# A change to a kernel

A Trainium2 kernel in raw Bass. Each change is traced through the code before it is run; then its result is given, and at the end why.

## The inputs

From the reference program:

~~~python
kernel_name = 'mk_decoder_preln_d1_seqx_r4_f9e012'
~~~

The reference program's inputs, by name, type and shape:

~~~text
x: float32 [1, 2048, 256]
ctx_1024: float32 [1, 1601, 256]
mask_BxSxS2_bf1: bool [1, 2048, 1601]
L0_attn_Wq: float32 [256, 256]
L0_attn_bq: float32 [256]
L0_attn_Wv: float32 [256, 256]
L0_attn_bv: float32 [256]
L0_attn_anomaly_matrix: float32 [256, 256]
L0_xattn_Wq: float32 [256, 256]
L0_xattn_Wkv: float32 [256, 512]
L0_xattn_Wo: float32 [256, 256]
L0_ffn_W1: float32 [4, 256, 1024]
L0_ffn_b1: float32 [4, 1024]
L0_ffn_W2: float32 [4, 1024, 256]
L0_ffn_b2: float32 [4, 256]
L0_ffn_Wg: float32 [256, 4]
L0_ffn_bg: float32 [4]
~~~

## The kernel

This version passes the check below. Parts that the changes do not touch are left out, as marked.

~~~python
from contextlib import ExitStack
import numpy as np
import concourse.bass as bass
from concourse import mybir
ALU = mybir.AluOpType
ACT = mybir.ActivationFunctionType
AX = mybir.AxisListType
F32 = mybir.dt.float32
F32R = mybir.dt.float32r
F16 = mybir.dt.float16
BF16 = mybir.dt.bfloat16
U8 = mybir.dt.uint8
I32 = mybir.dt.int32
U32 = mybir.dt.uint32
P = 128
N = 2048
D = 256
C = D // P
T = N // P
M = 1601
H = 4
HD = D // H
KB = 402
MP = 4 * KB
MC = -(-M // P)
MLAST = M - (MC - 1) * P
NB = N // 512
E = 4
DF = 1024
FC = DF // P
EPS = 1e-5
PAD_BIAS = -3.38e38
MAX_CAP = 3.0e38
MASKED = 3.4e38
REGION = N + P
SPARE = E * REGION
REC = D + 4
BLOCKS = T + E - 1
XROWS = SPARE + E * P
V_TOP = 4096.0
SELF_TOP = 16384.0
P_TOP = 16384.0
XHALF = 2 * 512
RING = 4
NOBODY = 65536.0
WE = 2 * C * DF
NG = -(-MC // 4)
XG = [range(4 * g, min(4 * g + 4, MC)) for g in range(NG)]
BANKS = {("x", 2, 2): 0, ("x", 2, 3): 1, ("xn",): 2, ("x", 3, 0): 0, ("xq",): 2, ("qs",): 2,
# ... lines 50 to 53 left out
def stage_of(use):
    if use[0] in ("s", "sum"):
        return 0
    if use[0] in ("xn", "xq", "qs") or (use[0] == "x" and (use[1] < 2 or use[1:] in ((2, 0), (2, 1)))):
        return 1
    return 2
def build(nc, io):
    with ExitStack() as ctx:
        emit(nc, io, ctx)
def emit(nc, io, ctx):
    def sb(name, shape, dt, on=None):
        return (on or ctx).enter_context(nc.sbuf_tensor(name, shape, dt))
    def sem(name):
        return ctx.enter_context(nc.semaphore(name))
    u_dram = nc.dram_tensor("u_dram", [T, P, 2 * C, P], F32, kind="Internal").ap()
    rows_dram = nc.dram_tensor("rows_dram", [XROWS, REC], F32, kind="Internal").ap()
    w1_dram = nc.dram_tensor("w1_dram", [2, T, P, 512], F32, kind="Internal").ap()
    w2_dram = nc.dram_tensor("w2_dram", [2, T, P, 512], F32, kind="Internal").ap()
    scores = ctx.enter_context(nc.psum_tensor("scores", [P, 4, 512], F32))
    flip = ctx.enter_context(nc.psum_tensor("flip", [P, 3, 512], F32))
    self_out = flip[:, 2, :]
    cross_out = ctx.enter_context(nc.psum_tensor("cross_out", [P, 512], F32))
    ident = sb("ident", [P, P], F32)
# ... lines 77 to 96 left out
    over = sb("over", [P, E, T], F32)
# ... lines 98 to 120 left out
    exp_self = sb("exp_self", [P, N], F32, keep)
    ps_self = sb("ps_self", [P, 4, 2, 512], F16, keep)
    constants_set = sem("constants_set")
    x_rows_loaded = [sem(f"x_rows_loaded{g}") for g in range(4)]
    biases_loaded = sem("biases_loaded")
    pro = ExitStack()
    w_raw = sb("w_raw", [P, 3, C, D], F32, pro)
    w_self = sb("w_self", [P, 3, 2, C, D], F32R, pro)
    x_all = sb("x_all", [P, T, D], F32, pro)
    mixed = sb("mixed", [P, 2, 2, C, D], F32R, pro)
    mixed_bias = sb("mixed_bias", [P, 2, C], F32, pro)
    bv_parts = sb("bv_parts", [1, 2, D], F32R, pro)
    one_row = sb("one_row", [1, P], F32R, pro)
    u_out = sb("u_out", [P, 4, 2 * C, P], F32R, pro)
    v_tmp = sb("v_tmp", [P, 2, D], F32, pro)
    v_bound = sb("v_bound", [P, 6], F32, pro)
    bound16 = sb("bound16", [P, 1], BF16, pro)
    stats_pro = sb("stats_pro", [P, T, 6], F32, pro)
    mv_pro = sb("mv_pro", [P, T, 2], F32, pro)
    var_eps = sb("var_eps", [P, T], F32, pro)
    rstd_pro = sb("rstd_pro", [P, T], F32, pro)
# ... lines 142 to 145 left out
    bq_col = sb("bq_col", [P, C], F32, pro)
    bv_row = sb("bv_row", [P, D], F32, pro)
    pro.close()
    keys_cross = sb("keys_cross", [P, 2, H, MP], F32R, keep)
    vals_cross = sb("vals_cross", [P, MC, H, 2, HD], F16, keep)
    pro2 = ExitStack()
    w2_raw = sb("w2_raw", [P, 4, C, D], F32, pro2)
    wk_dup = sb("wk_dup", [P, 2, C, H, 2, HD], F32R, pro2)
    wv_cross = sb("wv_cross", [P, 2, C, D], F32R, pro2)
    ctx_raw = sb("ctx_raw", [P, C, KB], F32, pro2)
    ctx_t = sb("ctx_t", [P, 2, C, MP], F32R, pro2)
    v_f32 = sb("v_f32", [P, MC, D], F32, pro2)
    v_max = sb("v_max", [P, 2, 4], F32, pro2)
    v_top = sb("v_top", [P, 2], F32, pro2)
    pro2.close()
    loop = ExitStack()
# ... lines 162 to 219 left out
    mixed_lo = sem("mixed_lo")
    bias_mixed = sem("bias_mixed")
    mixed_bias_set = sem("mixed_bias_set")
    pro_u_ready = sem("pro_u_ready")
    u_hi_ready = sem("u_hi_ready")
    u_lo_ready = sem("u_lo_ready")
    u_stored = sem("u_stored")
    pro_v_ready = sem("pro_v_ready")
    bv_hi = sem("bv_hi")
    bv_parts_set = sem("bv_parts_set")
    pro_v_hi = sem("pro_v_hi")
    bound_step = sem("bound_step")
    bound_summed = sem("bound_summed")
    bound_rooted = sem("bound_rooted")
    self_scale_step = sem("self_scale_step")
    pro_v_lo = sem("pro_v_lo")
    prologue_done = sem("prologue_done")
    cross_w_loaded = sem("cross_w_loaded")
    cross_w_hi = sem("cross_w_hi")
    cross_w_lo = sem("cross_w_lo")
    ctx_loaded = sem("ctx_loaded")
    ctx_hi = sem("ctx_hi")
    ctx_lo = sem("ctx_lo")
    cross_k_ready = sem("cross_k_ready")
    cross_k_hi = sem("cross_k_hi")
    cross_k_lo = sem("cross_k_lo")
    cross_v_ready = sem("cross_v_ready")
# ... lines 247 to 352 left out
    def bank(use):
        return BANKS[use]
    GROUPS = N // 512
    def value_chunks(n):
        return range(MC * n // (2 * H), MC * (n + 1) // (2 * H))
    block = ctx.enter_context(nc.Block())
    CONSTANTS = 15
    MIDDLE = 5
    def run_pipeline(eng, body, tiles=1):
        for j in (0, 1, 2):
            body(j, j)
        with eng.Fori(3, T - tiles, tiles) as j:
            for n in range(tiles):
                body(j + n, MIDDLE)
        for j in (T - 1, T, T + 1):
            body(j, j)
    def run_blocks(eng, body):
        for b in range(RING + 1):
            body(b, b)
        with eng.Fori(RING + 1, BLOCKS - 1 - RING, RING) as b:
            for n in range(RING):
                body(b + n, RING + 1 + n)
        for b in (BLOCKS - 2, BLOCKS - 1, BLOCKS):
            body(b, b)
    @block.sync
    def _(sp):
        x_rows = io["x"].rearrange("(t p) d -> p t d", p=P)
        sp.dma_start(x_all[:, 0:4, :], x_rows[:, 0:4, :]).then_inc(x_rows_loaded[0], 16)
        for n, w in enumerate(("WqT", "WvT", "AT")):
            sp.dma_start(w_raw[:, n, :, :], io[w].rearrange("(c p) n -> p c n", p=P)).then_inc(self_w_loaded, 16)
        for g in range(1, 4):
            sp.dma_start(x_all[:, 4 * g:4 * g + 4, :], x_rows[:, 4 * g:4 * g + 4, :]).then_inc(x_rows_loaded[g], 16)
        sp.dma_start(bq_col[:, :], io["bq"].rearrange("(c p) -> p c", p=P), allow_slow_non_contiguous=True).then_inc(biases_loaded, 16)
        sp.dma_start(bv_row[:, :], bass.AP(io["bv"].tensor, 0, [[0, P], [1, D]])).then_inc(biases_loaded, 16)
        sp.dma_start(bg_row[:, :], bass.AP(io["bg"].tensor, 0, [[0, P], [1, E]])).then_inc(biases_loaded, 16)
        sp.dma_start(wg[:, :, :], io["Wg"].rearrange("(c p) e -> p c e", p=P)).then_inc(biases_loaded, 16)
        wkv = io["Wkv"].rearrange("(c p) n -> p c n", p=P)
        sp.dma_start(w2_raw[:, 0, :, :], wkv[:, :, 0:D]).then_inc(cross_w_loaded, 16)
        sp.dma_start(w2_raw[:, 1, :, :], wkv[:, :, D:2 * D]).then_inc(cross_w_loaded, 16)
        sp.dma_start(w2_raw[:, 2, :, :], io["xWq"].rearrange("(c p) n -> p c n", p=P)).then_inc(cross_w_loaded, 16)
        sp.dma_start(w2_raw[:, 3, :, :], io["Wo"].rearrange("(c p) n -> p c n", p=P)).then_inc(cross_w_loaded, 16)
        def store_u(g):
            sp.wait_ge(u_lo_ready, C * (g + 1))
            sp.wait_ge(u_hi_ready, C * (g + 1))
            sp.dma_start(u_dram[4 * g:4 * g + 4].rearrange("t p c s -> p t c s"), u_out[:, :, :, :].bitcast(F32)).then_inc(u_stored, 16)
        ctx_v = io["ctxT"].rearrange("(c p) m -> p c m", p=P)
        for g in range(GROUPS):
            lo, hi = g * KB, min((g + 1) * KB, M)
            if g:
                sp.wait_ge(ctx_lo, g)
            sp.dma_start(ctx_raw[:, :, 0:hi - lo], ctx_v[:, :, lo:hi]).then_inc(ctx_loaded, 16)
            if g:
                store_u(g - 1)
        store_u(GROUPS - 1)
        sp.wait_ge(u_stored, 16 * GROUPS)
        sp.wait_ge(cross_w_lo, 4)
        def loads_a(t):
            sp.dma_start(u_tile[:, :, :].bitcast(F32), u_dram[bass.ds(t, 1), :, :, :].rearrange("a p c s -> p (a c) s")).then_inc(u_loaded, 16)
        def loads_x(t):
            sp.dma_start(x_tile[:, :], io["x"][bass.ds(t * P, P), :]).then_inc(x_loaded, 16)
        def loads_m(t):
            sp.dma_start(mask_tile[:, :], io["mask"][bass.ds(t * P, P), :]).then_inc(mask_loaded, 16)
        w1_pieces = io["W1"].rearrange("e (q r) (s f) -> (e q) (r s) f", q=4, s=2)
        w2_pieces = io["W2"].rearrange("e (q r p) d -> (e q) p r d", q=4, p=P)
        def load_piece(t):
            sp.dma_start(w_piece[:, 0, :].bitcast(F32), w1_pieces[bass.ds(t, 1), :, :].rearrange("a p f -> p (a f)")).then_inc(piece_loaded, 16)
            sp.dma_start(w_piece[:, 1, :].bitcast(F32).rearrange("p (r d) -> p r d", r=2),
                         w2_pieces[bass.ds(t, 1), :, :, :].rearrange("a p r d -> p (a r) d")).then_inc(piece_loaded, 16)
        def keep_piece(t):
            for part, held in ((0, w_high), (1, w_piece)):
                sp.dma_start(w1_dram[part, bass.ds(t, 1), :, :].rearrange("a p f -> p (a f)"), held[:, 0, :].bitcast(F32)).then_inc(piece_kept, 16)
                sp.dma_start(w2_dram[part, bass.ds(t, 1), :, :].rearrange("a p f -> p (a f)"), held[:, 1, :].bitcast(F32)).then_inc(piece_kept, 16)
        regions = rows_dram[0:SPARE, :].rearrange("(e b p) c -> b p e c", e=E, p=P)
        def first_pads():
            sp.dma_start(regions[0, :, :, :], pads[:, :].unsqueeze(1).broadcast_to([P, E, REC])).then_inc(pads_out, 16)
        def pad_block(t):
            sp.wait_ge(pads_out, 16 * t)
            sp.dma_start(regions[bass.ds(t, 1), :, :, :].rearrange("a p e c -> p (a e) c"),
                         pads[:, :].unsqueeze(1).broadcast_to([P, E, REC])).then_inc(pads_out, 16)
# ... lines 432 to 462 left out
        def load_w1(e):
            whole = w1s[:, e * WE:(e + 1) * WE].bitcast(F32).rearrange("p (two c f) -> p two c f", two=2, c=C)
            for part in range(2):
                sp.dma_start(whole[:, part, :, :], w1_parts[part, e, :, :, :].rearrange("c p f -> p c f")).then_inc(w1_loaded, 16)
        def load_w2(e):
            whole = w2s[:, e * WE:(e + 1) * WE].bitcast(F32).rearrange("p (two q f) -> p two q f", two=2, q=4)
            for part in range(2):
                sp.dma_start(whole[:, part, :, :], w2_parts[part, e, :, :, :].rearrange("q p f -> p q f")).then_inc(w2_loaded, 16)
# ... lines 471 to 487 left out
        def load_rows(b, k):
            if k >= 1:
                sp.wait_ge(rows_loaded, 16 * b)
            row = sp.value_load(table[0:1, 0, bass.ds(b, 1)], min_val=0, max_val=XROWS - P)
            sp.dma_start(rows[:, k % RING, :], rows_dram[bass.ds(row, P), :]).then_inc(rows_loaded, 16)
        for b in range(2):
            load_rows(b, b)
        def blocks(b, k):
            if k < BLOCKS - 2:
                if k >= 2:
                    sp.wait_ge(f_base, b - 1)
                    sp.wait_ge(f_who, b - 1)
                load_rows(b + 2, k + 2)
# ... lines 501 to 596 left out
            def norm(b, k):
                pool.wait_ge(f_eps, b + 1)
                pool.tensor_tensor(rs_f[:, 1:2], rs_f[:, 0:1], minus_half[:, 0:1], ALU.pow).then_inc(f_rstd, 1)
                if k >= RING:
                    pool.wait_ge(f_stored, 16 * (b - RING + 1))
                pool.wait_ge(rows_loaded, 16 * (b + 1))
                pool.tensor_copy(who[:, k % RING, :], rows[:, k % RING, D:D + 1]).wait_op(constants_set, CONSTANTS, "sem-ge").then_inc(f_who, 1)
# ... lines 604 to 619 left out
    def _(pe):
        def three(out, lhs, rhs, first=True, last=True):
            n = 0
            for c in range(C):
                for a, b in ((0, 0), (0, 1), (1, 0)):
                    mm = pe.matmul(out, lhs(a, c), rhs(b, c), start=(n == 0 and first), stop=(n == 3 * C - 1 and last))
                    n += 1
            return mm
        def self_u(g):
            for o in range(C):
                if g == 0:
                    pe.wait_ge(mixed_lo, 2)
                pe.wait_ge(pro_xt_lo, C * (g + 1))
                if g:
                    pe.wait_ge(u_lo_ready, C * (g - 1) + o + 1)
                three(scores[:, o, :], lambda a, c: mixed[:, 1, a, c, o * P:(o + 1) * P],
                      lambda b, c: keys_self[:, b, c, g * 512:(g + 1) * 512]).then_inc(pro_u_ready, 1)
        pe.wait_ge(constants_set, CONSTANTS)
        def flip_x_pro(g):
            for c in range(C):
                if g:
                    pe.wait_ge(rows_scaled, 4 * (g + 1))
                    pe.wait_ge(pro_xt_lo, C * (g - 1) + c + 1)
                for n in range(4):
                    if g == 0:
                        pe.wait_ge(rows_scaled, n + 1)
                    tr = pe.transpose(flip[:, c, n * P:(n + 1) * P], x_all[:, 4 * g + n, c * P:(c + 1) * P], ident[:, :])
                tr.then_inc(pro_flipped, 1)
# ... lines 648 to 652 left out
        pe.wait_ge(bound_step, 2)
        pe.matmul(scores[:, 3, 0:1], ones[:, :], bound16[:, :], start=True, stop=True).then_inc(bound_summed, 1)
        flip_x_pro(0)
        pe.wait_ge(biases_loaded, 64)
# ... lines 657 to 664 left out
                       lambda b, c: w_self[:, 0, b, c, :])
        mm.then_inc(mixed_ready, 1)
        def self_v(g):
            for n in range(4):
                if g == 0:
                    pe.wait_ge(self_w_lo, 3)
                    pe.wait_ge(bv_parts_set, 2)
                    pe.wait_ge(bound_step, 3)
                pe.wait_ge(pro_xt_lo, C * (g + 1))
                if g and n % 2 == 0:
                    pe.wait_ge(pro_v_lo, 2 * (g - 1) + n // 2 + 1)
                out = scores[:, 2 + n // 2, (n % 2) * D:(n % 2 + 1) * D]
                for part in range(2):
                    pe.matmul(out, one_row[:, :], bv_parts[:, part, :], start=(part == 0), stop=False)
                three(out, lambda a, c: keys_self[:, a, c, (4 * g + n) * P:(4 * g + n + 1) * P],
                      lambda b, c: w_self[:, 1, b, c, :], first=False).then_inc(pro_v_ready, 1)
        self_v(0)
        pe.wait_ge(mixed_lo, 1)
        for o in range(C):
            mm = three(scores[:, 0, o * D:(o + 1) * D], lambda a, c: mixed[:, 0, a, c, o * P:(o + 1) * P],
# ... lines 685 to 702 left out
        for m in range(MC):
            rows = P if m < MC - 1 else MLAST
            if m == 0:
                pe.wait_ge(cross_w_lo, 2)
            pe.wait_ge(ctx_lo, (m * P + rows - 1) // KB + 1)
            if m >= 2:
                pe.wait_ge(cross_v_copied, m - 1)
            three(flip[0:rows, m % 2, 0:D], lambda a, c: ctx_t[:, a, c, m * P:m * P + rows],
                  lambda b, c: wv_cross[:, b, c, :]).then_inc(cross_v_ready, 1)
        for g in range(4):
            for h in range(H):
                if g:
                    pe.wait_ge(cross_k_lo, H * (g - 1) + h + 1)
                elif h < 2:
                    pe.wait_ge(u_lo_ready, C * GROUPS)
                else:
                    pe.wait_ge(pro_v_lo, 2 * GROUPS)
                three(scores[:, h, 0:KB], lambda a, c: wk_dup[:, a, c, h, :, :],
                      lambda b, c: ctx_t[:, b, c, g * KB:(g + 1) * KB]).then_inc(cross_k_ready, 1)
        pe.wait_ge(cross_k_lo, 4 * H)
        def self_scores(j, k, n):
            if n == 0:
                pe.wait_ge(u_loaded, 16 * (j + 1))
            if k >= 2:
                pe.wait_ge(cross_max_half if n < 2 else cross_max_ready, 4 * (j - 1))
            elif k == 1:
                pe.wait_ge(self_exp, 1 + n // 2)
            three(scores[:, n, :], lambda a, c: u_tile[:, a * C + c, :],
                  lambda b, c: keys_self[:, b, c, n * 512:(n + 1) * 512]).then_inc(scores_ready, 1)
        def self_flip(j, k, g):
            use = ("s", g)
            if g % 2 == 0:
                pe.wait_ge(self_exp, 2 * j + g // 2 + 1)
            for n in range(4):
                m = 4 * g + n
                tr = pe.transpose(flip[:, bank(use), n * P:(n + 1) * P], exp_self[:, m * P:(m + 1) * P], ident[:, :])
            tr.then_inc(self_flipped, 1)
        def self_values(j, k, g):
            pe.wait_ge(self_p_lo, 4 * j + g + 1)
            for n in range(4):
                m = 4 * g + n
                for a, b in ((0, 0), (0, 1), (1, 0)):
                    mm = pe.matmul(self_out[:, 0:D], ps_self[:, g, a, n * P:(n + 1) * P], vals_self[:, m, b, :],
                                   start=(m == 0 and a == 0 and b == 0), stop=(m == T - 1 and a == 1))
            mm.then_inc(self_p_used, 1)
        def cross_scores(j, k, h, half):
            if h == 0 and half == 0:
                pe.wait_ge(qt_ready, j)
            if h == 0 and k < T:
                pe.wait_ge(self_exp, 2 * j + half + 1)
            if h > 0 or k >= T:
                pe.wait_ge(cross_max_ready if half else cross_max_half, 4 * (j - 1) + h)
            for n in (2 * half, 2 * half + 1):
                for part in range(2):
                    mm = pe.matmul(scores[:, n, 0:KB], qt[:, h, :], keys_cross[:, part, h, n * KB:(n + 1) * KB],
                                   start=(part == 0), stop=(part == 1))
            mm.then_inc(cross_scores_ready, 1)
        def cross_flip(j, k, h, g):
            use = ("x", h, g)
            t = j - stage_of(use)
            if g % 2 == 0:
                pe.wait_ge(cross_exp_ready, 8 * t + 2 * h + g // 2 + 1)
            for n, m in enumerate(XG[g]):
                rows = P if m < MC - 1 else MLAST
                tr = pe.transpose(flip[0:rows, bank(use), n * P:(n + 1) * P], exp_cross[:, h % 2, m * P:m * P + rows], ident[:, :])
            tr.then_inc(cross_flipped, 1)
        def cross_values(j, k, h, g):
            t = j - (2 if (h, g) in ((2, 0), (2, 1)) else stage_of(("x", h, g)))
            pe.wait_ge(cross_p_lo, 16 * t + 4 * h + g + 1)
            if h == 0 and g == 0 and k >= 2:
                pe.wait_ge(o_summed, t)
            for n, m in enumerate(XG[g]):
                rows = P if m < MC - 1 else MLAST
                pe.matmul(cross_out[:, h * P:(h + 1) * P], ps_cross[0:rows, g, 0, n * P:(n + 1) * P],
                          vals_cross[0:rows, m, h, :, :], start=(m == 0), stop=False, skip_group_check=True)
                mm = pe.matmul(cross_out[:, h * P:h * P + HD], ps_cross[0:rows, g, 1, n * P:(n + 1) * P],
                               vals_cross[0:rows, m, h, 0, :], start=False, stop=(m == MC - 1), skip_group_check=True)
            mm.then_inc(cross_p_used, 1)
        def small(use, j, k, ready, value, filled, work):
            pe.wait_ge(ready, value)
            work(flip[:, bank(use), :]).then_inc(filled, 1)
        def flip_row(src):
            def work(out):
                for c in range(C):
                    tr = pe.transpose(out[:, c * P:(c + 1) * P], src[:, c * P:(c + 1) * P], ident[:, :])
                return tr
            return work
        def flip_queries(out):
            for h in range(H):
                tr = pe.transpose(out[:, h * P:(h + 1) * P], qs[:, h, :, :].bitcast(F32), ident[:, :])
            return tr
        def gate(out):
            for c in range(C):
                mm = pe.matmul(out[:, 0:E], x3t[:, c, :], wg[:, c, :], start=(c == 0), stop=(c == C - 1))
            return mm
        def rank(out):
            pe.matmul(out[:, 0:E], below[:, :], onehot16[:, :], start=True, stop=True)
            return pe.matmul(out[:, E:2 * E], ones[:, :], onehot16[:, :], start=True, stop=True)
# ... lines 801 to 959 left out
        def warm(count):
            for n in range(count):
                pe.transpose(scores[:, 3, 0:P], ident[:, :], ident[:, :])
# ... lines 963 to 965 left out
        def flip_x(b, k):
            pe.wait_ge(f_xn, b + 1)
            for c in range(C):
                tr = pe.transpose(self_out[:, c * P:(c + 1) * P], xn_f[:, c * P:(c + 1) * P], ident[:, :])
            tr.then_inc(f_x_flipped, 1)
# ... lines 971 to 1006 left out
    def _(act):
        def copy(out, in_, **kw):
            return act.activation(out, in_, ACT.Copy, **kw)
        act.wait_ge(self_w_loaded, 16 * 3)
        copy(w_self[:, 2, 0, :, :], w_raw[:, 2, :, :]).then_inc(self_w_hi, 1)
        act.wait_ge(wq_flipped, 1)
        copy(w_self[:, 0, 0, :, :], scores[:, 0, :].rearrange("p (c n) -> p c n", c=C)).then_inc(self_w_hi, 1)
        copy(w_self[:, 1, 0, :, :], w_raw[:, 1, :, :]).then_inc(self_w_hi, 1)
        def u_hi(g):
            for o in range(C):
                act.wait_ge(pro_u_ready, C * g + o + 1)
                if g:
                    act.wait_ge(u_stored, 16 * g)
                act.wait_ge(mixed_bias_set, 2)
                act.activation(u_out[:, :, o, :], scores[:, o, :].rearrange("p (t s) -> p t s", t=4), ACT.Identity,
                               bias=mixed_bias[:, 1, o:o + 1]).then_inc(u_hi_ready, 1)
        def xt_hi_pro(g):
            for c in range(C):
                act.wait_ge(pro_flipped, C * g + c + 1)
                copy(keys_self[:, 0, c, g * 512:(g + 1) * 512], flip[:, c, :]).then_inc(pro_xt_hi, 1)
        def v_hi(g):
            for n in range(2):
                act.wait_ge(pro_v_ready, 4 * g + 2 * n + 2)
                act.wait_ge(self_scale_step, 2)
                act.activation(vals_self[:, 4 * g + 2 * n:4 * g + 2 * n + 2, 0, :],
                               scores[:, 2 + n, :].rearrange("p (m d) -> p m d", m=2), ACT.Copy,
                               scale=self_scale[:, 0:1]).then_inc(pro_v_hi, 1)
        xt_hi_pro(0)
        act.wait_ge(biases_loaded, 64)
        copy(bv_parts[:, 0, :], bv_row[0:1, :]).then_inc(bv_hi, 1)
        act.wait_ge(mixed_ready, 1)
        copy(mixed[:, 0, 0, :, :], scores[:, 1, :].rearrange("p (c n) -> p c n", c=C)).then_inc(mixed_hi, 1)
        v_hi(0)
        act.wait_ge(mixed_ready, 2)
        copy(mixed[:, 1, 0, :, :], scores[:, 0, :].rearrange("p (c n) -> p c n", c=C), scale=1.0 / 16.0).then_inc(mixed_hi, 1)
        for g in range(GROUPS):
            if g:
# ... lines 1044 to 1047 left out
            if g == 0:
                act.wait_ge(cross_w_loaded, 64)
                for dup in range(2):
                    copy(wk_dup[:, 0, :, :, dup, :], w2_raw[:, 0, :, :].rearrange("p c (h d) -> p c h d", h=H)).then_inc(cross_w_hi, 1)
                for n, w in ((1, wv_cross), (2, wq_cross), (3, wo_cross)):
                    copy(w[:, 0, :, :], w2_raw[:, n, :, :]).then_inc(cross_w_hi, 1)
            act.wait_ge(ctx_loaded, 16 * (g + 1))
            act.wait_ge(v_scale_step, 1)
            copy(ctx_t[:, 0, :, g * KB:min((g + 1) * KB, M)], ctx_raw[:, :, 0:min(KB, M - g * KB)]).then_inc(ctx_hi, 1)
        for m in range(MC):
            rows = P if m < MC - 1 else MLAST
            act.wait_ge(cross_v_ready, m + 1)
            act.wait_ge(v_pool_step, 1)
            copy(v_f32[0:rows, m, :], flip[0:rows, m % 2, 0:D]).then_inc(cross_v_copied, 1)
        act.wait_ge(u_stored, 16 * GROUPS)
        act.wait_ge(u_lo_ready, C * GROUPS)
        act.wait_ge(pro_v_lo, 2 * GROUPS)
        for g in range(4):
            for h in range(H):
                act.wait_ge(cross_k_ready, H * g + h + 1)
                copy(keys_cross[:, 0, h, g * KB:(g + 1) * KB], scores[:, h, 0:KB]).then_inc(cross_k_hi, 1)
                if g >= 2:
                    for m in value_chunks(H * (g - 2) + h):
                        act.wait_ge(v_scale_step, 4)
                        act.activation(vals_cross[:, m, :, 0, :], v_f32[:, m, :].rearrange("p (h d) -> p h d", h=H), ACT.Copy,
                                       scale=v_scale[:, 0:1]).then_inc(cross_v_hi, 1)
        copy(barrier[:, 0:1], ident[:, 0:1]).then_inc(prologue_done, 1)
        act.wait_ge(prologue_done, 3)
        def piece_high(j):
            act.wait_ge(piece_loaded, 32 * (j + 1))
            copy(w_high[:, :, :], w_piece[:, :, :].bitcast(F32)).then_inc(piece_hi, 1)
        def cross_hi(j, k, h, g):
            use = ("x", h, g)
            t = j - stage_of(use)
            act.wait_ge(cross_flipped, 16 * t + 4 * h + g + 1)
            if h + g + k > 3 + 0:
                pass
            w = len(XG[g]) * P
            rows = P if g < NG - 1 else MLAST
            if not (k == 1 and h == 0):
                act.wait_ge(cross_p_used, 16 * t + 4 * h + g - 3)
            copy(ps_cross[0:rows, g, 0, 0:w], flip[0:rows, bank(use), 0:w]).then_inc(cross_p_hi, 1)
        def self_hi(j, k, g):
            act.wait_ge(self_flipped, 4 * j + g + 1)
            if k >= 1:
                act.wait_ge(self_p_used, 4 * j + g - 3)
            copy(ps_self[:, g, 0, :], flip[:, bank(("s", g)), :], scale=P_TOP).then_inc(self_p_hi, 1)
        def body(j, k):
            a, b, c = k < T, 1 <= k <= T, k >= 2
            if c:
                cross_hi(j, k, 2, 2)
            if b:
                act.wait_ge(xn_flipped, j)
                copy(xt[:, 0, :, :], flip[:, bank(("xn",)), 0:D].rearrange("p (c s) -> p c s", c=C)).then_inc(xt_hi, 1)
            if c:
                cross_hi(j, k, 2, 3)
            if a:
                piece_high(j)
            if b:
                act.wait_ge(q_ready, j)
                if k >= 2:
                    act.wait_ge(q_flipped, j - 1)
                copy(qs[:, :, 0, :], flip[:, bank(("xq",)), 0:D].rearrange("p (h d) -> p h d", h=H)).then_inc(qs_hi, 1)
            if c:
                cross_hi(j, k, 3, 0)
# ... lines 1113 to 1166 left out
        def self_exps(j, k, half):
            if half == 0:
                act.wait_ge(self_max, j + 1)
                if k >= 1:
                    act.wait_ge(self_p_used, 4 * j)
                    act.wait_ge(x1_ready, j)
            banks = slice(half * NB // 2, (half + 1) * NB // 2)
            act.activation(exp_self[:, half * N // 2:(half + 1) * N // 2].rearrange("p (n s) -> p n s", n=NB // 2),
                           scores[:, banks, :], ACT.Exp, bias=sneg[:, 0:1],
                           accum_out=sden[:, half:half + 1]).then_inc(self_exp, 1)
        def cross_exp(j, k, h, half):
            if half == 0:
                act.wait_ge(cross_max_ready, 4 * (j - 1) + h + 1)
                if h == 0 and k >= 2:
                    act.wait_ge(o_step, 3 * (j - 1))
            cols = slice(XHALF, MP) if half else slice(0, XHALF)
            act.activation(exp_cross[:, h % 2, cols], exp_cross[:, h % 2, cols], ACT.Exp, bias=xneg[:, h % 2, 1:2],
                           scale=-1.0, accum_out=xden[:, half, h:h + 1]).then_inc(cross_exp_ready, 1)
# ... lines 1185 to 1187 left out
        def blocks(b, k):
            def x_hi_f(b):
                act.wait_ge(f_x_flipped, b + 1)
                copy(xt_f[:, 0, :, :], self_out[:, 0:D].rearrange("p (c s) -> p c s", c=C)).then_inc(f_xt_hi, 1)
            def gelu(b, n):
                act.wait_ge(f_bias, 2 * b + n + 1)
                cols = slice(n * 512, (n + 1) * 512)
                act.activation(hidden[:, cols], hidden[:, cols], ACT.Gelu).then_inc(f_gelu, 1)
            if k == 0:
                x_hi_f(0)
            if k >= 1:
                for n in range(2):
                    act.wait_ge(f_h_flipped, 2 * (b - 1) + n + 1)
                    if k >= 2:
                        act.wait_ge(f_y, b - 1)
                    copy(ht[:, 0, 4 * n:4 * n + 4, :], flip[:, n, :].rearrange("p (c s) -> p c s", c=4)).then_inc(f_ht_hi, 1)
            if k < BLOCKS:
                gelu(b, 0)
# ... lines 1206 to 1211 left out
    def _(dve):
        def low(out, full, hi):
            return dve.tensor_tensor(out, full, hi, ALU.subtract)
        def statistics_pro(g):
            tiles = range(4 * g, 4 * g + 4)
            dve.wait_ge(x_rows_loaded[g], 16)
            for t in tiles:
                dve.bn_stats(stats_pro[:, t, :], x_all[:, t, :]).then_inc(pro_stats, 1)
            dve.wait_ge(pro_stats, 8 * g + 4)
            for t in tiles:
                dve.bn_aggr(mv_pro[:, t, :], stats_pro[:, t, :]).then_inc(pro_stats, 1)
            dve.wait_ge(pro_stats, 8 * g + 8)
            dve.tensor_scalar(var_eps[:, 4 * g:4 * g + 4], mv_pro[:, 4 * g:4 * g + 4, 1], EPS, None, ALU.add).then_inc(pro_var_ready, 1)
        def scale_rows(g):
            cols = slice(4 * g, 4 * g + 4)
            dve.wait_ge(pro_powers, 2 * g + 2)
            dve.scalar_tensor_tensor(out=norms[:, cols], in0=rstd_pro[:, cols], scalar=float(D) ** 0.5, in1=std_pro[:, cols],
                                     op0=ALU.mult, op1=ALU.mult).then_inc(norm_step, 1)
            dve.wait_ge(norm_step, 4 * g + 1)
            dve.tensor_scalar(norm_eps[:, cols], norms[:, cols], 1e-9, None, ALU.add).then_inc(norm_step, 1)
            dve.wait_ge(norm_step, 4 * g + 2)
            dve.reciprocal(norm_inv[:, cols], norm_eps[:, cols]).then_inc(norm_step, 1)
            dve.wait_ge(norm_step, 4 * g + 3)
            dve.tensor_tensor(row_scale[:, cols], norm_inv[:, cols], rstd_pro[:, cols], ALU.mult).then_inc(norm_step, 1)
            dve.wait_ge(norm_step, 4 * g + 4)
            for t in range(4 * g, 4 * g + 4):
                dve.tensor_scalar(x_all[:, t, :], x_all[:, t, :], mv_pro[:, t, 0:1], row_scale[:, t:t + 1],
                                  ALU.subtract, ALU.mult).then_inc(rows_scaled, 1)
        def xt_lo_pro(g):
            for c in range(C):
                dve.wait_ge(pro_xt_hi, C * g + c + 1)
                low(keys_self[:, 1, c, g * 512:(g + 1) * 512], flip[:, c, :],
                    keys_self[:, 0, c, g * 512:(g + 1) * 512].bitcast(F32)).then_inc(pro_xt_lo, 1)
        def u_lo(g):
            for o in range(C):
                dve.wait_ge(u_hi_ready, C * g + o + 1)
                dve.scalar_tensor_tensor(out=u_out[:, :, C + o, :], in0=scores[:, o, :].rearrange("p (t s) -> p t s", t=4),
                                         scalar=mixed_bias[:, 1, o:o + 1], in1=u_out[:, :, o, :].bitcast(F32), op0=ALU.add,
                                         op1=ALU.subtract).then_inc(u_lo_ready, 1)
        dve.memset(ctx_t[:, :, :, M:MP].bitcast(F32), 0.0).then_inc(v_scale_step, 1)
        dve.memset(one_row[:, :].bitcast(F32), 1.0).then_inc(bv_parts_set, 1)
        def v_lo(g):
            for n in range(2):
                dve.wait_ge(pro_v_hi, 2 * g + n + 1)
                dve.scalar_tensor_tensor(out=vals_self[:, 4 * g + 2 * n:4 * g + 2 * n + 2, 1, :],
                                         in0=scores[:, 2 + n, :].rearrange("p (m d) -> p m d", m=2), scalar=self_scale[:, 0:1],
                                         in1=vals_self[:, 4 * g + 2 * n:4 * g + 2 * n + 2, 0, :], op0=ALU.mult,
                                         op1=ALU.subtract).then_inc(pro_v_lo, 1)
        statistics_pro(0)
        dve.wait_ge(self_w_loaded, 48)
        dve.tensor_tensor_reduce(v_tmp[:, :, :].rearrange("p c n -> p (c n)"), w_raw[:, 1, :, :].rearrange("p c n -> p (c n)"),
                                 w_raw[:, 1, :, :].rearrange("p c n -> p (c n)"), 1.0, 0.0, ALU.mult, ALU.add,
                                 v_bound[:, 0:1]).then_inc(bound_step, 1)
        dve.wait_ge(bound_step, 1)
        dve.tensor_scalar(bound16[:, :], v_bound[:, 0:1], 1.02, None, ALU.mult).then_inc(bound_step, 1)
        scale_rows(0)
        dve.wait_ge(self_w_hi, 1)
        low(w_self[:, 2, 1, :, :], w_raw[:, 2, :, :], w_self[:, 2, 0, :, :].bitcast(F32)).then_inc(self_w_lo, 1)
        dve.wait_ge(self_w_hi, 2)
        low(w_self[:, 0, 1, :, :], scores[:, 0, :].rearrange("p (c n) -> p c n", c=C),
            w_self[:, 0, 0, :, :].bitcast(F32)).then_inc(self_w_lo, 1)
        xt_lo_pro(0)
        dve.wait_ge(self_w_hi, 3)
        low(w_self[:, 1, 1, :, :], w_raw[:, 1, :, :], w_self[:, 1, 0, :, :].bitcast(F32)).then_inc(self_w_lo, 1)
        dve.wait_ge(bound_summed, 1)
        dve.tensor_copy(v_bound[:, 1:2], scores[:, 3, 0:1]).then_inc(bound_step, 1)
        dve.wait_ge(biases_loaded, 64)
        dve.wait_ge(bv_hi, 1)
        low(bv_parts[:, 1, :], bv_row[0:1, :], bv_parts[:, 0, :].bitcast(F32)).then_inc(bv_parts_set, 1)
        statistics_pro(1)
        dve.tensor_reduce(v_bound[:, 3:4], bv_row[:, :], AX.X, ALU.max, apply_absolute_value=True).then_inc(bound_step, 1)
        dve.wait_ge(mixed_hi, 1)
        low(mixed[:, 0, 1, :, :], scores[:, 1, :].rearrange("p (c n) -> p c n", c=C),
            mixed[:, 0, 0, :, :].bitcast(F32)).then_inc(mixed_lo, 1)
        dve.wait_ge(bound_step, 4)
        dve.wait_ge(bound_rooted, 1)
        dve.tensor_tensor(v_bound[:, 4:5], v_bound[:, 2:3], v_bound[:, 3:4], ALU.add).then_inc(bound_step, 1)
        dve.wait_ge(bound_step, 5)
        dve.tensor_scalar(v_bound[:, 5:6], v_bound[:, 4:5], 1e-30, 1.0 / SELF_TOP, ALU.max, ALU.mult).then_inc(bound_step, 1)
        dve.wait_ge(bound_step, 6)
        dve.reciprocal(self_scale[:, 0:1], v_bound[:, 5:6]).then_inc(self_scale_step, 1)
        dve.tensor_scalar(self_scale[:, 1:2], v_bound[:, 5:6], 1.0 / P_TOP, None, ALU.mult).then_inc(self_scale_step, 1)
        dve.wait_ge(self_scale_step, 2)
        dve.wait_ge(bias_mixed, 1)
        dve.tensor_copy(mixed_bias[:, 0, :], cross_out[:, 8:8 + C]).then_inc(mixed_bias_set, 1)
        scale_rows(1)
        v_lo(0)
        dve.wait_ge(mixed_hi, 2)
        dve.scalar_tensor_tensor(out=mixed[:, 1, 1, :, :], in0=scores[:, 0, :].rearrange("p (c n) -> p c n", c=C), scalar=1.0 / 16.0,
                                 in1=mixed[:, 1, 0, :, :].bitcast(F32), op0=ALU.mult, op1=ALU.subtract).then_inc(mixed_lo, 1)
        for g in range(GROUPS):
            if g:
# ... lines 1304 to 1306 left out
            if g == 0:
                dve.wait_ge(bias_mixed, 2)
                dve.tensor_scalar(mixed_bias[:, 1, :], cross_out[:, 16:16 + C], 1.0 / 16.0, None, ALU.mult).then_inc(mixed_bias_set, 1)
                dve.wait_ge(mixed_bias_set, 2)
            if g < GROUPS - 2:
# ... lines 1312 to 1323 left out
            if g == 2:
                for n, w in ((1, wv_cross), (2, wq_cross), (3, wo_cross)):
                    dve.wait_ge(cross_w_hi, 2 + n)
                    low(w[:, 1, :, :], w2_raw[:, n, :, :], w[:, 0, :, :].bitcast(F32)).then_inc(cross_w_lo, 1)
            dve.wait_ge(ctx_hi, g + 1)
            cols = slice(g * KB, min((g + 1) * KB, M))
            low(ctx_t[:, 1, :, cols], ctx_raw[:, :, 0:min(KB, M - g * KB)], ctx_t[:, 0, :, cols].bitcast(F32)).then_inc(ctx_lo, 1)
        dve.wait_ge(u_stored, 16 * GROUPS)
        for g in range(4):
            for h in range(H):
                if g == 0:
                    dve.wait_ge(cross_v_copied, MC)
                    dve.tensor_reduce(v_max[:, 0, h:h + 1], v_f32[:, MC * h // H:MC * (h + 1) // H, :], AX.XY, ALU.max,
                                      apply_absolute_value=True).then_inc(v_max_part, 1)
                dve.wait_ge(cross_k_hi, H * g + h + 1)
                cols = slice(g * KB, (g + 1) * KB)
                low(keys_cross[:, 1, h, cols], scores[:, h, 0:KB], keys_cross[:, 0, h, cols].bitcast(F32)).then_inc(cross_k_lo, 1)
                if g == 1 and h == H - 1:
                    dve.wait_ge(v_pool_step, 2)
                    dve.tensor_reduce(v_top[:, 0:1], v_max[:, 1, :], AX.X, ALU.max).then_inc(v_top_ready, 1)
                    dve.wait_ge(v_top_ready, 1)
                    dve.tensor_scalar(v_top[:, 1:2], v_top[:, 0:1], 1e-30, 1.0 / V_TOP, ALU.max, ALU.mult).then_inc(v_scale_step, 1)
                    dve.wait_ge(v_scale_step, 2)
                    dve.tensor_copy(v_scale[:, 1:2], v_top[:, 1:2]).then_inc(v_scale_step, 1)
# ... lines 1348 to 1355 left out
        dve.wait_ge(norm_step, 16)
        dve.tensor_scalar(norms[:, :], norms[:, :], self_scale[:, 1:2], None, ALU.mult).then_inc(norm_step, 1)
        dve.wait_ge(norm_step, 17)
        dve.wait_ge(cross_v_lo, MC)
        dve.wait_ge(cross_k_lo, 4 * H)
        dve.tensor_copy(barrier[:, 1:2], ident[:, 0:1]).then_inc(prologue_done, 2)
        dve.wait_ge(prologue_done, 3)
        def cross_lo(j, k, h, g):
            use = ("x", h, g)
            t = j - stage_of(use)
            w = len(XG[g]) * P
            rows = P if g < NG - 1 else MLAST
            dve.wait_ge(cross_p_hi, 16 * t + 4 * h + g + 1)
            low(ps_cross[0:rows, g, 1, 0:w], flip[0:rows, bank(use), 0:w], ps_cross[0:rows, g, 0, 0:w]).then_inc(cross_p_lo, 1)
        def self_lo(j, k, g):
            dve.wait_ge(self_p_hi, 4 * j + g + 1)
            dve.scalar_tensor_tensor(out=ps_self[:, g, 1, :], in0=flip[:, bank(("s", g)), :], scalar=P_TOP,
                                     in1=ps_self[:, g, 0, :], op0=ALU.mult, op1=ALU.subtract).then_inc(self_p_lo, 1)
        def part_max(j, k, n):
            dve.wait_ge(scores_ready, 4 * j + n + 1)
            dve.tensor_reduce(smax[:, n:n + 1], scores[:, n, :], AX.X, ALU.max).then_inc(max_part, 1)
        def cross_max(j, k, h, half):
            dve.wait_ge(cross_scores_ready, 8 * (j - 1) + 2 * h + half + 1)
# ... lines 1379 to 1530 left out
            def after(n):
                dve.wait_ge(gate_step, 6 * (j - 2) + n)
# ... lines 1533 to 1554 left out
        def ranks(j, k):
            dve.wait_ge(rank_ready, j - 1)
            dve.tensor_tensor(rank_e[:, :], flip[:, bank(("rank",)), 0:E], seen[:, :], ALU.add).then_inc(rank_added, 1)
            dve.wait_ge(rank_added, j - 1)
            dve.tensor_tensor(seen[:, :], flip[:, bank(("rank",)), E:2 * E], seen[:, :], ALU.add).then_inc(rank_used, 1)
        def destination(j, k):
            dve.tensor_tensor_reduce(gsc[:, 5, :], rank_e[:, :], onehot[:, :], 1.0, 0.0, ALU.mult, ALU.add,
                                     dest[:, 0:1]).then_inc(dest_step, 1)
            dve.wait_ge(dest_step, j - 1)
            if k > 2:
                dve.wait_ge(routed, 16 * (j - 2))
            dve.tensor_copy(dest_i[:, :], dest[:, :]).then_inc(dest_ready, 1)
# ... lines 1567 to 1569 left out
        def step(op):
            steps[0] += 1
            op.then_inc(table_step, 1)
            dve.wait_ge(table_step, steps[0])
# ... lines 1574 to 1608 left out
        def normalise(b, k):
            dve.wait_ge(f_rstd, b + 1)
            if k >= 1:
                dve.wait_ge(f_x_flipped, b)
            dve.tensor_scalar(xn_f[:, :], rows[:, k % RING, 0:D], mv_f[:, 0:1], rs_f[:, 1:2], ALU.subtract,
                              ALU.mult).then_inc(f_xn, 1)
        def blocks(b, k):
            def x_lo_f(b):
                dve.wait_ge(f_xt_hi, b + 1)
                low(xt_f[:, 1, :, :], self_out[:, 0:D].rearrange("p (c s) -> p c s", c=C),
                    xt_f[:, 0, :, :].bitcast(F32)).then_inc(f_xt_lo, 1)
# ... lines 1620 to 1656 left out
def kernel(**inputs):
# ... lines 1658 to 1661 left out
    def array(name):
        return _np.asarray(inputs[name])
# ... lines 1664 to 1684 left out
    for name, a in laid_out.items():
        arrays[name] = _np.ascontiguousarray(a)
        io[name] = nc.dram_tensor(name, arrays[name].shape, _mybir.dt.from_np(arrays[name].dtype), kind="ExternalInput").ap()
    io["out"] = nc.dram_tensor("out", (N, D), F32, kind="ExternalOutput").ap()
# ... lines 1689 to 1692 left out
~~~

## The check

Each version is built for the chip and then run in the instruction-level simulator with its race detector on. The run must end, and the outputs must be finite and agree with the reference within bounds. A version can fail by a data race, a semaphore race, a deadlock, NaN or inf, wrong values, a read of memory that it has not written, or a refusal by the build. The simulator fills memory that was never written with NaN and refuses most reads of bytes that still belong to an earlier tile.

## Change 1, to the kernel above

~~~diff
--- before.py
+++ after.py
@@ -129,10 +129,9 @@
     x_all = sb("x_all", [P, T, D], F32, pro)
     mixed = sb("mixed", [P, 2, 2, C, D], F32R, pro)
     mixed_bias = sb("mixed_bias", [P, 2, C], F32, pro)
-    bv_parts = sb("bv_parts", [1, 2, D], F32R, pro)
-    one_row = sb("one_row", [1, P], F32R, pro)
-    u_out = sb("u_out", [P, 4, 2 * C, P], F32R, pro)
-    v_tmp = sb("v_tmp", [P, 2, D], F32, pro)
+    bv_parts = sb("bv_parts", [2, 2, D], F32R, pro)
+    one_row = sb("one_row", [2, P], F32R, pro)
+    u_out = sb("u_out", [P, 2, 4, 2 * C, P], F32R, pro)
     v_bound = sb("v_bound", [P, 6], F32, pro)
     bound16 = sb("bound16", [P, 1], BF16, pro)
     stats_pro = sb("stats_pro", [P, T, 6], F32, pro)
@@ -152,7 +151,7 @@
     w2_raw = sb("w2_raw", [P, 4, C, D], F32, pro2)
     wk_dup = sb("wk_dup", [P, 2, C, H, 2, HD], F32R, pro2)
     wv_cross = sb("wv_cross", [P, 2, C, D], F32R, pro2)
-    ctx_raw = sb("ctx_raw", [P, C, KB], F32, pro2)
+    ctx_raw = sb("ctx_raw", [P, 3, C, KB], F32, pro2)
     ctx_t = sb("ctx_t", [P, 2, C, MP], F32R, pro2)
     v_f32 = sb("v_f32", [P, MC, D], F32, pro2)
     v_max = sb("v_max", [P, 2, 4], F32, pro2)
@@ -223,7 +222,7 @@
     pro_u_ready = sem("pro_u_ready")
     u_hi_ready = sem("u_hi_ready")
     u_lo_ready = sem("u_lo_ready")
-    u_stored = sem("u_stored")
+    u_stored = [sem(f"u_stored{g}") for g in range(2)]
     pro_v_ready = sem("pro_v_ready")
     bv_hi = sem("bv_hi")
     bv_parts_set = sem("bv_parts_set")
@@ -237,7 +236,7 @@
     cross_w_loaded = sem("cross_w_loaded")
     cross_w_hi = sem("cross_w_hi")
     cross_w_lo = sem("cross_w_lo")
-    ctx_loaded = sem("ctx_loaded")
+    ctx_loaded = [sem(f"ctx_loaded{g}") for g in range(4)]
     ctx_hi = sem("ctx_hi")
     ctx_lo = sem("ctx_lo")
     cross_k_ready = sem("cross_k_ready")
@@ -394,17 +393,18 @@
         def store_u(g):
             sp.wait_ge(u_lo_ready, C * (g + 1))
             sp.wait_ge(u_hi_ready, C * (g + 1))
-            sp.dma_start(u_dram[4 * g:4 * g + 4].rearrange("t p c s -> p t c s"), u_out[:, :, :, :].bitcast(F32)).then_inc(u_stored, 16)
+            sp.dma_start(u_dram[4 * g:4 * g + 4].rearrange("t p c s -> p t c s"), u_out[:, g % 2, :, :, :].bitcast(F32)).then_inc(u_stored[g % 2], 16)
         ctx_v = io["ctxT"].rearrange("(c p) m -> p c m", p=P)
         for g in range(GROUPS):
             lo, hi = g * KB, min((g + 1) * KB, M)
-            if g:
-                sp.wait_ge(ctx_lo, g)
-            sp.dma_start(ctx_raw[:, :, 0:hi - lo], ctx_v[:, :, lo:hi]).then_inc(ctx_loaded, 16)
-            if g:
-                store_u(g - 1)
-        store_u(GROUPS - 1)
-        sp.wait_ge(u_stored, 16 * GROUPS)
+            if g == 3:
+                store_u(0)
+                sp.wait_ge(ctx_lo, 1)
+            sp.dma_start(ctx_raw[:, g % 3, :, 0:hi - lo], ctx_v[:, :, lo:hi]).then_inc(ctx_loaded[g], 16)
+        for g in range(1, GROUPS):
+            store_u(g)
+        sp.wait_ge(u_stored[0], 16 * GROUPS // 2)
+        sp.wait_ge(u_stored[1], 16 * GROUPS // 2)
         sp.wait_ge(cross_w_lo, 4)
         def loads_a(t):
             sp.dma_start(u_tile[:, :, :].bitcast(F32), u_dram[bass.ds(t, 1), :, :, :].rearrange("a p c s -> p (a c) s")).then_inc(u_loaded, 16)
@@ -668,14 +668,13 @@
             for n in range(4):
                 if g == 0:
                     pe.wait_ge(self_w_lo, 3)
-                    pe.wait_ge(bv_parts_set, 2)
+                    pe.wait_ge(bv_parts_set, 4)
                     pe.wait_ge(bound_step, 3)
                 pe.wait_ge(pro_xt_lo, C * (g + 1))
                 if g and n % 2 == 0:
                     pe.wait_ge(pro_v_lo, 2 * (g - 1) + n // 2 + 1)
                 out = scores[:, 2 + n // 2, (n % 2) * D:(n % 2 + 1) * D]
-                for part in range(2):
-                    pe.matmul(out, one_row[:, :], bv_parts[:, part, :], start=(part == 0), stop=False)
+                pe.matmul(out, one_row[:, :], bv_parts[:, 0, :], start=True, stop=False)
                 three(out, lambda a, c: keys_self[:, a, c, (4 * g + n) * P:(4 * g + n + 1) * P],
                       lambda b, c: w_self[:, 1, b, c, :], first=False).then_inc(pro_v_ready, 1)
         self_v(0)
@@ -1015,10 +1014,10 @@
         def u_hi(g):
             for o in range(C):
                 act.wait_ge(pro_u_ready, C * g + o + 1)
-                if g:
-                    act.wait_ge(u_stored, 16 * g)
+                if g >= 2:
+                    act.wait_ge(u_stored[g % 2], 16 * (g // 2))
                 act.wait_ge(mixed_bias_set, 2)
-                act.activation(u_out[:, :, o, :], scores[:, o, :].rearrange("p (t s) -> p t s", t=4), ACT.Identity,
+                act.activation(u_out[:, g % 2, :, o, :], scores[:, o, :].rearrange("p (t s) -> p t s", t=4), ACT.Identity,
                                bias=mixed_bias[:, 1, o:o + 1]).then_inc(u_hi_ready, 1)
         def xt_hi_pro(g):
             for c in range(C):
@@ -1033,7 +1032,7 @@
                                scale=self_scale[:, 0:1]).then_inc(pro_v_hi, 1)
         xt_hi_pro(0)
         act.wait_ge(biases_loaded, 64)
-        copy(bv_parts[:, 0, :], bv_row[0:1, :]).then_inc(bv_hi, 1)
+        copy(bv_parts[:, 0, :], bv_row[0:2, :]).then_inc(bv_hi, 1)
         act.wait_ge(mixed_ready, 1)
         copy(mixed[:, 0, 0, :, :], scores[:, 1, :].rearrange("p (c n) -> p c n", c=C)).then_inc(mixed_hi, 1)
         v_hi(0)
@@ -1051,15 +1050,16 @@
                     copy(wk_dup[:, 0, :, :, dup, :], w2_raw[:, 0, :, :].rearrange("p c (h d) -> p c h d", h=H)).then_inc(cross_w_hi, 1)
                 for n, w in ((1, wv_cross), (2, wq_cross), (3, wo_cross)):
                     copy(w[:, 0, :, :], w2_raw[:, n, :, :]).then_inc(cross_w_hi, 1)
-            act.wait_ge(ctx_loaded, 16 * (g + 1))
+            act.wait_ge(ctx_loaded[g], 16)
             act.wait_ge(v_scale_step, 1)
-            copy(ctx_t[:, 0, :, g * KB:min((g + 1) * KB, M)], ctx_raw[:, :, 0:min(KB, M - g * KB)]).then_inc(ctx_hi, 1)
+            copy(ctx_t[:, 0, :, g * KB:min((g + 1) * KB, M)], ctx_raw[:, g % 3, :, 0:min(KB, M - g * KB)]).then_inc(ctx_hi, 1)
         for m in range(MC):
             rows = P if m < MC - 1 else MLAST
             act.wait_ge(cross_v_ready, m + 1)
             act.wait_ge(v_pool_step, 1)
             copy(v_f32[0:rows, m, :], flip[0:rows, m % 2, 0:D]).then_inc(cross_v_copied, 1)
-        act.wait_ge(u_stored, 16 * GROUPS)
+        act.wait_ge(u_stored[0], 16 * GROUPS // 2)
+        act.wait_ge(u_stored[1], 16 * GROUPS // 2)
         act.wait_ge(u_lo_ready, C * GROUPS)
         act.wait_ge(pro_v_lo, 2 * GROUPS)
         for g in range(4):
@@ -1245,8 +1245,8 @@
         def u_lo(g):
             for o in range(C):
                 dve.wait_ge(u_hi_ready, C * g + o + 1)
-                dve.scalar_tensor_tensor(out=u_out[:, :, C + o, :], in0=scores[:, o, :].rearrange("p (t s) -> p t s", t=4),
-                                         scalar=mixed_bias[:, 1, o:o + 1], in1=u_out[:, :, o, :].bitcast(F32), op0=ALU.add,
+                dve.scalar_tensor_tensor(out=u_out[:, g % 2, :, C + o, :], in0=scores[:, o, :].rearrange("p (t s) -> p t s", t=4),
+                                         scalar=mixed_bias[:, 1, o:o + 1], in1=u_out[:, g % 2, :, o, :].bitcast(F32), op0=ALU.add,
                                          op1=ALU.subtract).then_inc(u_lo_ready, 1)
         dve.memset(ctx_t[:, :, :, M:MP].bitcast(F32), 0.0).then_inc(v_scale_step, 1)
         dve.memset(one_row[:, :].bitcast(F32), 1.0).then_inc(bv_parts_set, 1)
@@ -1259,7 +1259,7 @@
                                          op1=ALU.subtract).then_inc(pro_v_lo, 1)
         statistics_pro(0)
         dve.wait_ge(self_w_loaded, 48)
-        dve.tensor_tensor_reduce(v_tmp[:, :, :].rearrange("p c n -> p (c n)"), w_raw[:, 1, :, :].rearrange("p c n -> p (c n)"),
+        dve.tensor_tensor_reduce(exp_self[:, 0:2 * D], w_raw[:, 1, :, :].rearrange("p c n -> p (c n)"),
                                  w_raw[:, 1, :, :].rearrange("p c n -> p (c n)"), 1.0, 0.0, ALU.mult, ALU.add,
                                  v_bound[:, 0:1]).then_inc(bound_step, 1)
         dve.wait_ge(bound_step, 1)
@@ -1277,7 +1277,13 @@
         dve.tensor_copy(v_bound[:, 1:2], scores[:, 3, 0:1]).then_inc(bound_step, 1)
         dve.wait_ge(biases_loaded, 64)
         dve.wait_ge(bv_hi, 1)
-        low(bv_parts[:, 1, :], bv_row[0:1, :], bv_parts[:, 0, :].bitcast(F32)).then_inc(bv_parts_set, 1)
+        low(bv_parts[:, 1, :], bv_row[0:2, :], bv_parts[:, 0, :].bitcast(F32)).then_inc(bv_parts_set, 1)
+        dve.wait_ge(constants_set, CONSTANTS)
+        dve.wait_ge(bv_parts_set, 2)
+        dve.tensor_scalar(bv_parts[:, 1, :], bv_parts[:, 1, :].bitcast(F32), ident[0:2, 1:2], None, ALU.mult).then_inc(bv_parts_set, 1)
+        dve.wait_ge(bv_parts_set, 3)
+        dve.scalar_tensor_tensor(out=bv_parts[:, 0, :], in0=bv_parts[:, 0, :].bitcast(F32), scalar=ident[0:2, 0:1],
+                                 in1=bv_parts[:, 1, :].bitcast(F32), op0=ALU.mult, op1=ALU.add).then_inc(bv_parts_set, 1)
         statistics_pro(1)
         dve.tensor_reduce(v_bound[:, 3:4], bv_row[:, :], AX.X, ALU.max, apply_absolute_value=True).then_inc(bound_step, 1)
         dve.wait_ge(mixed_hi, 1)
@@ -1327,8 +1333,9 @@
                     low(w[:, 1, :, :], w2_raw[:, n, :, :], w[:, 0, :, :].bitcast(F32)).then_inc(cross_w_lo, 1)
             dve.wait_ge(ctx_hi, g + 1)
             cols = slice(g * KB, min((g + 1) * KB, M))
-            low(ctx_t[:, 1, :, cols], ctx_raw[:, :, 0:min(KB, M - g * KB)], ctx_t[:, 0, :, cols].bitcast(F32)).then_inc(ctx_lo, 1)
-        dve.wait_ge(u_stored, 16 * GROUPS)
+            low(ctx_t[:, 1, :, cols], ctx_raw[:, g % 3, :, 0:min(KB, M - g * KB)], ctx_t[:, 0, :, cols].bitcast(F32)).then_inc(ctx_lo, 1)
+        dve.wait_ge(u_stored[0], 16 * GROUPS // 2)
+        dve.wait_ge(u_stored[1], 16 * GROUPS // 2)
         for g in range(4):
             for h in range(H):
                 if g == 0:
~~~

### Trace

1. The diff in order.
 - Allocations: `bv_parts` and `one_row` go from 1 to 2 partitions, `u_out` gains a leading dim of 2, and `v_tmp` goes.
 - `ctx_raw` gains a dim of 3.
 - `u_stored` becomes 2 semaphores and `ctx_loaded` becomes 4.
 - SP: `store_u` uses slot `g % 2`. Context loads use slot `g % 3`, and the stores move.
 - PE: one bias matmul replaces two, with `bv_parts_set` waited to 4.
 - ACT: `u_hi` and the context copy are re-indexed, and the bias copy takes two rows.
 - DVE: `u_lo` and the context low are re-indexed, the reduction's scratch becomes `exp_self`, and two operations build the two-row bias.

2. Space in `pro` comes first. After `pro.close()`, `keys_cross` (2·4·1608·4 = 51456 B) and `vals_cross` (13·4·2·64·2 = 13312 B) follow, so `w2_raw` starts 64768 B above the base of `pro`. `w2_raw` and `ctx_raw` are loaded while `pro` is live. Does the larger `pro` now reach `w2_raw`?
 - Up to `x_all`: `w_raw` 6144, `w_self` 12288, `x_all` 16384, sum 34816.
 - `mixed` 8192 and `mixed_bias` 16 give 43024. `bv_parts` 2048 gives 45072, `one_row` 512 gives 45584, `u_out` 16384 gives 61968.
 - `v_bound` 24, `bound16` 2, `stats_pro` 384, `mv_pro` 128, `var_eps` 64, `rstd_pro` 64 give 62634. `bq_col` 8 and `bv_row` 1024 give 63666.
 - That leaves 1102 B for small-tensor padding and the four omitted lines 142 to 145. The code's per-tile columns, such as `norm_eps`, are T·4 = 64 B each, so four would need 256 B. Keeping `v_tmp` (2048 B) would have crossed the line. The printed sizes show no overlap; the omitted sizes are not visible.

3. `pro2` grows by 2·2·402·4 = 6432 B, to about 69 KiB. The total with `keep` and the always-live tensors cannot be formed, since lines 77 to 120 are partly omitted. The semaphore count rises by 4, and its total is also hidden.

4. `keys_cross` and `vals_cross` overlay `u_out`, now at 45584 to 61968 before padding. ACT waits `u_stored[0]` and `u_stored[1]` at `16 * GROUPS // 2` = 32 each, plus `u_lo_ready` 8 and `pro_v_lo` 8, before the first `keys_cross` write. All four stores and the last readers are finished by then. DVE's low writes follow `cross_k_hi`, and it waits on both store semaphores too.

5. `u_out` slots. Groups 0 and 1 write slots 0 and 1 with no wait, both fresh. At g=2 ACT waits `u_stored[0]` ≥ 16·1, and at g=3 `u_stored[1]` ≥ 16. Could the g=2 store's increments meet the first wait? `store_u(2)` needs `u_hi_ready` 6, which ACT raises only after that wait, so only store 0 can supply the 16. Slot 1 follows the same argument. DVE's `u_lo(2)` waits `u_hi_ready` 5 and 6, so its write to the low half also follows store 0. The per-buffer semaphores also satisfy the Trainium skill's DMA rule that two in-flight transfers should not share a count whose intermediate value is waited on.

6. Context slots. Loads 0, 1 and 2 go to slots 0, 1 and 2 at once, with a semaphore each. Load 3 reuses slot 0 after `sp.wait_ge(ctx_lo, 1)`. DVE raises that on its low for g=0, which itself waited `ctx_hi` 1, so both ACT's and DVE's reads are finished. Group 3 spans 1206 to 1601, which is 395 columns, within 402. Its readers take `min(KB, M - g * KB)` = 395 as well, so no unwritten column is read.

7. Does the moved `store_u(0)` make a cycle? Load 3 waits on `u_lo_ready` 2, `u_hi_ready` 2 and `ctx_lo` 1, all products of group 0. Loads 0 to 2 no longer wait at all. ACT's `u_hi(2)` needs store 0, and `u_hi(3)` needs store 1. Store 1 sits after load 3 and needs group 1's u plus `ctx_lo` 1. None of these needs group 2 or 3 of ACT. The placement of `u_hi` in the loop is in omitted lines 1044 to 1047, but a call one group early would still depend only on earlier groups. No cycle follows.

8. Removed waits: SP loses `ctx_lo` 2 and 3 ahead of its later loads. Could `loads_a` then overwrite live `pro2` bytes early? SP still waits `u_lo_ready` 8 through `store_u(3)`, both store semaphores, and `cross_w_lo` 4. `pro2`'s first tensor, `w2_raw`, keeps its place and its guard `cross_w_lo`; `ctx_raw` lies 20480 B in, after `wk_dup` and `wv_cross`, which PE still reads after `ctx_lo` 3. Any load reaching that far would have needed a different guard than the removed one. The loop tensors are not printed.

9. Bias rows. ACT writes hi to both partitions from `bv_row[0:2, :]`, which the broadcast load filled on all 128. DVE's low writes lo and raises `bv_parts_set` to 2 (the `one_row` memset gave 1). Then `bv_parts[:, 1, :]` is multiplied by `ident[0:2, 1:2]` = (0, 1), giving (0, lo). Then slot 0 = hi·(1, 0) + (0, lo) = (hi, lo). Waits at 2 and 3 separate the same-engine dependent operations, as the Trainium skill's VectorE page demands. PE's wait at 4 matches the four increments. `one_row` is two rows of ones, so a contraction over K=2 gives hi + lo, the old sum of two matmuls. The values were already F32R, and multiplying by 1 and adding 0 preserves them.

10. Operand legality: both inputs and the pointer scalars start at partition 0 in SBUF, so no quadrant mismatch arises. Outputs are F32R with float32 views as inputs, the form `low` already uses.

11. Is `dve.wait_ge(constants_set, CONSTANTS)` able to block? DVE has already passed `bound_summed` 1, which PE raises only after its own wait on `constants_set` 15. The count is complete and `ident` is written.

12. PSUM group: the single bias matmul has `start=True`, then `three(..., first=False)` finishes the half-bank. The next half's start clears the bank's bits, but the previous half's accumulation has already been issued to its stop, and TensorE writes land in order.

13. `exp_self[:, 0:2 * D]` is 512 of 2048 fp32 columns, the same count as the inputs. It belongs to `keep`, disjoint from `pro`. The next printed writer is `self_exps`, after ACT's `prologue_done` 3, which needs DVE's increment of 2 at the end of its prologue. No printed line reads the scratch product.

14. Weighing: every printed count, slot and order closes. The riskiest new access is the larger `u_out` beside the early `w2_raw` load; it closes on 63666 B printed against 64768 B, with small omitted tensors. Next is load 3 into slot 0, closed by `sp.wait_ge(ctx_lo, 1)`. The remaining risk lies in hidden totals. The forecast is a pass.

Verdict before the run: it passes the check (chance of passing: 85 in 100).

### Result

The version passed the check.

## Why change 1 passed

A near version failed with a data race:

~~~text
RaceCondition: Single-core race (core 0)
WRITE(w2_raw) without proper synchronization with prior op WRITE(bq_col) that updates biases_loaded to 16, but this WRITE only waited on biases_loaded >= 0. Both are SDMA packets (numbered per (queue, engine) ring, over the whole run, in the order their producers registered them): prior is packets on HWDGE queue of SP (qSPDynamicHW) engines 0,1,2,3,4,5,6,7,8,9,10,11,12,13,14,15 (#7 on engine 0); current is packets on HWDGE queue of SP (qSPDynamicHW) engines 0,1,2,3,4,5,6,7,8,9,10,11,12,13,14,15 (#11 on engine 0): same ring (engine 0), but no packet from #7 up to (not including) #11 carries DMB [cut]
[cut]
~~~

From that version to this one (the hunks that bear on the fault; 8 others are left out):

~~~diff
--- before.py
+++ after.py
@@ -131,8 +131,6 @@
     mixed_bias = sb("mixed_bias", [P, 2, C], F32, pro)
     bv_parts = sb("bv_parts", [2, 2, D], F32R, pro)
-    bv_mixed = sb("bv_mixed", [2, D], F32R, pro)
     one_row = sb("one_row", [2, P], F32R, pro)
     u_out = sb("u_out", [P, 2, 4, 2 * C, P], F32R, pro)
-    v_tmp = sb("v_tmp", [P, 2, D], F32, pro)
     v_bound = sb("v_bound", [P, 6], F32, pro)
     bound16 = sb("bound16", [P, 1], BF16, pro)
@@ -676,5 +675,5 @@
                     pe.wait_ge(pro_v_lo, 2 * (g - 1) + n // 2 + 1)
                 out = scores[:, 2 + n // 2, (n % 2) * D:(n % 2 + 1) * D]
-                pe.matmul(out, one_row[:, :], bv_mixed[:, :], start=True, stop=False)
+                pe.matmul(out, one_row[:, :], bv_parts[:, 0, :], start=True, stop=False)
                 three(out, lambda a, c: keys_self[:, a, c, (4 * g + n) * P:(4 * g + n + 1) * P],
                       lambda b, c: w_self[:, 1, b, c, :], first=False).then_inc(pro_v_ready, 1)
@@ -1260,5 +1260,5 @@
         statistics_pro(0)
         dve.wait_ge(self_w_loaded, 48)
-        dve.tensor_tensor_reduce(v_tmp[:, :, :].rearrange("p c n -> p (c n)"), w_raw[:, 1, :, :].rearrange("p c n -> p (c n)"),
+        dve.tensor_tensor_reduce(exp_self[:, 0:2 * D], w_raw[:, 1, :, :].rearrange("p c n -> p (c n)"),
                                  w_raw[:, 1, :, :].rearrange("p c n -> p (c n)"), 1.0, 0.0, ALU.mult, ALU.add,
                                  v_bound[:, 0:1]).then_inc(bound_step, 1)
@@ -1283,5 +1283,5 @@
         dve.tensor_scalar(bv_parts[:, 1, :], bv_parts[:, 1, :].bitcast(F32), ident[0:2, 1:2], None, ALU.mult).then_inc(bv_parts_set, 1)
         dve.wait_ge(bv_parts_set, 3)
-        dve.scalar_tensor_tensor(out=bv_mixed[:, :], in0=bv_parts[:, 0, :].bitcast(F32), scalar=ident[0:2, 0:1],
+        dve.scalar_tensor_tensor(out=bv_parts[:, 0, :], in0=bv_parts[:, 0, :].bitcast(F32), scalar=ident[0:2, 0:1],
                                  in1=bv_parts[:, 1, :].bitcast(F32), op0=ALU.mult, op1=ALU.add).then_inc(bv_parts_set, 1)
         statistics_pro(1)
~~~

The tightest place is address space. `w2_raw` is allocated after `pro.close()`, behind `keys_cross` (51456 B) and `vals_cross` (13312 B), so it starts 64768 B above the base of `pro`. SP loads it with no wait while `pro` is live; only disjoint addresses protect that load. Doubling `u_out` adds 8192 B. In this version the printed `pro` tensors total 63666 B, leaving 1102 B for the omitted allocations and padding. The removed `v_tmp` and the scratch output `exp_self[:, 0:2 * D]`, which lies in `keep`, keep it under.

The near version kept `v_tmp` (2048 B) and added `bv_mixed` (1024 B): 66738 B printed. `bq_col`, after 62634 B of printed tensors here, then follows at least 65706 B, inside the 8192 B of `w2_raw`. Its message names that pair: WRITE(w2_raw) against WRITE(bq_col), both DMAs on SP's queue, with `biases_loaded` waited on at 0. The message gives the rule: being on the same ring did not order the two writes. The Trainium skill's DMA page agrees that one queue does not order writes.

Writing the mixed bias back into `bv_parts[:, 0, :]` removes the other 1024 B; the waits on `bv_parts_set` at 2 and 3 order that in-place reuse, and PE's wait at 4 covers its read.

On a chip. No chip run of this version is shown, and a pass in the simulator leaves that open.

The trace in hindsight. The forecast was right. Step 2 decided it: it found the 64768 B boundary, the 63666 B printed sum, and that "Keeping `v_tmp` (2048 B) would have crossed the line"; recounted, 65714 B. The near run bears this out. Step 3 is false in "to about 69 KiB": the `pro2` tensors total 69208 B, about 67.6 KiB. The pass settles, for the build and simulator, the doubts of steps 2 and 3: the omitted tensors of `pro`, the space total and the semaphore count. Step 7 on the placement of `u_hi`, and step 8 in "Any load reaching that far would have needed a different guard", rested on left-out lines; the pass shows no fault there.

To carry over. When a buffer grows in a scope whose addresses are reused by a tensor that is loaded early with no wait, add up both sides in bytes, since DMA queue order does not order two writes that overlap.
